# First-hop accumulation table split into even and odd copies that are summed when the second hop loads them

A Trainium2 kernel in raw Bass, reviewed for correctness before it was run.

## The reference

~~~python
import numpy as np
import jax
import jax.numpy as jnp
def _softmax(x, axis=-1):
    return jax.nn.softmax(x, axis=axis)
def _gelu(x):
    return jax.nn.gelu(x, approximate=True)
def _silu(x):
    return jax.nn.silu(x)
def _sigmoid(x):
    return jax.nn.sigmoid(x)
def _layernorm(x, axis=-1, eps=1e-05):
    m = jnp.mean(x, axis=axis, keepdims=True)
    v = jnp.var(x, axis=axis, keepdims=True)
    return (x - m) / jnp.sqrt(v + eps)
def _scatter_add(tgt, idx, src, axis=0):
    return tgt.at[idx].add(src)
def _segment_sum(src, seg, n):
    return jax.ops.segment_sum(src, seg, n)
kernel_name = 'mk_gnn_preln_d4_gnn_r64_25ff53'
def setup_inputs(seed: int=0):
    np.random.seed(seed)
    _w = jnp.asarray
    def _rec_inputs():
        import jax
        import jax.numpy as jnp
        _gk = jax.random.key(seed)
        x = -0.000202 + 1 * jax.random.normal(jax.random.fold_in(_gk, 1), (100000, 64), jnp.float32)
        src = jax.random.randint(jax.random.fold_in(_gk, 2), (50000,), 0, 100000, jnp.int32)
        dst = jax.random.randint(jax.random.fold_in(_gk, 3), (50000,), 0, 100000, jnp.int32)
        _o = jnp.argsort(dst, stable=True)
        src = src[_o]
        dst = dst[_o]
        edge_attr_32 = 0.000216709 + 1.00012 * jax.random.normal(jax.random.fold_in(_gk, 12), (50000, 32), jnp.float32)
        edge_weight = jax.random.uniform(jax.random.fold_in(_gk, 14), (50000,), jnp.float32, 0.0, 1)
        return (x, src, dst, edge_attr_32, edge_weight)
    x, src, dst, edge_attr_32, edge_weight = _rec_inputs()
    def _L0_gnn_setup():
        import jax, jax.numpy as jnp
        import numpy as np
        N_NODES = 100000
        def _spmm(edge_index, edge_weight, x):
            dst, src = (edge_index[0], edge_index[1])
            msgs = edge_weight[:, None] * x[src]
            return jax.ops.segment_sum(msgs, dst, num_segments=N_NODES)
        key = jax.random.key(seed)
        k1, k2, k3, k4 = jax.random.split(key, 4)
        N, E, D = (N_NODES, 50000, 64)
        features = jax.random.normal(k1, (N, D), dtype=jnp.float32)
        edge_weight = jax.random.uniform(k2, (E,), dtype=jnp.float32)
        dst = jax.random.randint(k3, (E,), 0, N)
        src = jax.random.randint(k4, (E,), 0, N)
        edge_index = jnp.stack([dst, src]).astype(jnp.int64)
        return {'features': features, 'edge_weight': edge_weight, 'edge_index': edge_index, 'degree': 2}
    _L0_gnn_all = _L0_gnn_setup()
    _L0_gnn_in = {k: v for k, v in _L0_gnn_all.items() if k in ()}
    del _L0_gnn_all
    def _L1_gnn_setup():
        import jax, jax.numpy as jnp
        import numpy as np
        N = 100000
        M = 25000
        IN_C = 64
        OUT_C = 64
        key = jax.random.key(seed)
        k1, k2, k3 = jax.random.split(key, 3)
        x = jax.random.normal(k1, (N, IN_C), dtype=jnp.float32)
        edge_index = jax.random.randint(k2, (2, M), 0, N, dtype=jnp.int64)
        limit = np.sqrt(6.0 / (IN_C + OUT_C))
        W = jax.random.uniform(k3, (IN_C, OUT_C), dtype=jnp.float32, minval=-limit, maxval=limit)
        b = jnp.zeros((OUT_C,), dtype=jnp.float32)
        return {'x': x, 'edge_index': edge_index, 'W': W, 'b': b}
    _L1_gnn_all = _L1_gnn_setup()
    _L1_gnn_in = {k: v for k, v in _L1_gnn_all.items() if k in ('W', 'b')}
    del _L1_gnn_all
    def _L2_gnn_setup():
        import jax, jax.numpy as jnp
        import numpy as np
        N_NODES = 100000
        N_EDGES = 25000
        DIM = 64
        key = jax.random.key(seed)
        k1, k2, k3, k4 = jax.random.split(key, 4)
        x = jax.random.normal(k1, (N_NODES, DIM), dtype=jnp.float32)
        edge_index = jax.random.randint(k2, (2, N_EDGES), 0, N_NODES, dtype=jnp.int64)
        W1 = jax.random.normal(k3, (DIM, DIM), dtype=jnp.float32) * 0.05
        b1 = jnp.zeros((DIM,), dtype=jnp.float32)
        W2 = jax.random.normal(k4, (DIM, DIM), dtype=jnp.float32) * 0.05
        b2 = jnp.zeros((DIM,), dtype=jnp.float32)
        return {'x': x, 'edge_index': edge_index, 'W1': W1, 'b1': b1, 'W2': W2, 'b2': b2}
    _L2_gnn_all = _L2_gnn_setup()
    _L2_gnn_in = {k: v for k, v in _L2_gnn_all.items() if k in ('W1', 'b1', 'W2', 'b2')}
    del _L2_gnn_all
    def _L3_gnn_setup():
        import jax, jax.numpy as jnp
        import numpy as np
        N_NODES = 50000
        N_EDGES = 12500
        D_NODE = 64
        D_EDGE = 32
        D_HID = 128
        def _mlp(x, W1, b1, W2, b2):
            return jax.nn.relu(x @ W1 + b1) @ W2 + b2
        key = jax.random.key(seed)
        ks = jax.random.split(key, 12)
        inp = {'nodes': jax.random.normal(ks[0], (N_NODES, D_NODE), dtype=jnp.float32), 'row': jax.random.randint(ks[1], (N_EDGES,), 0, N_NODES, dtype=jnp.int32), 'col': jax.random.randint(ks[2], (N_EDGES,), 0, N_NODES, dtype=jnp.int32), 'edge_features': jax.random.normal(ks[3], (N_EDGES, D_EDGE), dtype=jnp.float32)}
        d_in_msg = 2 * D_NODE + D_EDGE
        inp['mW1'] = jax.random.normal(ks[4], (d_in_msg, D_HID), dtype=jnp.float32) / np.sqrt(d_in_msg)
        inp['mb1'] = jnp.zeros((D_HID,), dtype=jnp.float32)
        inp['mW2'] = jax.random.normal(ks[5], (D_HID, D_NODE), dtype=jnp.float32) / np.sqrt(D_HID)
        inp['mb2'] = jnp.zeros((D_NODE,), dtype=jnp.float32)
        d_in_upd = 2 * D_NODE
        inp['uW1'] = jax.random.normal(ks[6], (d_in_upd, D_HID), dtype=jnp.float32) / np.sqrt(d_in_upd)
        inp['ub1'] = jnp.zeros((D_HID,), dtype=jnp.float32)
        inp['uW2'] = jax.random.normal(ks[7], (D_HID, D_NODE), dtype=jnp.float32) / np.sqrt(D_HID)
        inp['ub2'] = jnp.zeros((D_NODE,), dtype=jnp.float32)
        return inp
    _L3_gnn_all = _L3_gnn_setup()
    _L3_gnn_in = {k: v for k, v in _L3_gnn_all.items() if k in ('mW1', 'mb1', 'mW2', 'mb2', 'uW1', 'ub1', 'uW2', 'ub2')}
    del _L3_gnn_all
    return {'x': x, 'src': src, 'dst': dst, 'edge_attr_32': edge_attr_32, 'edge_weight': edge_weight, 'L1_gnn_W': _L1_gnn_in['W'], 'L1_gnn_b': _L1_gnn_in['b'], 'L2_gnn_W1': _L2_gnn_in['W1'], 'L2_gnn_b1': _L2_gnn_in['b1'], 'L2_gnn_W2': _L2_gnn_in['W2'], 'L2_gnn_b2': _L2_gnn_in['b2'], 'L3_gnn_mW1': _L3_gnn_in['mW1'], 'L3_gnn_mb1': _L3_gnn_in['mb1'], 'L3_gnn_mW2': _L3_gnn_in['mW2'], 'L3_gnn_mb2': _L3_gnn_in['mb2'], 'L3_gnn_uW1': _L3_gnn_in['uW1'], 'L3_gnn_ub1': _L3_gnn_in['ub1'], 'L3_gnn_uW2': _L3_gnn_in['uW2'], 'L3_gnn_ub2': _L3_gnn_in['ub2']}
def reference(x, src, dst, edge_attr_32, edge_weight, L1_gnn_W, L1_gnn_b, L2_gnn_W1, L2_gnn_b1, L2_gnn_W2, L2_gnn_b2, L3_gnn_mW1, L3_gnn_mb1, L3_gnn_mW2, L3_gnn_mb2, L3_gnn_uW1, L3_gnn_ub1, L3_gnn_uW2, L3_gnn_ub2):
    import jax
    import jax.numpy as jnp
    def _L0_gnn_ref(features, edge_weight, edge_index, degree):
        import jax, jax.numpy as jnp
        import numpy as np
        N_NODES = 100000
        def _spmm(edge_index, edge_weight, x):
            dst, src = (edge_index[0], edge_index[1])
            msgs = edge_weight[:, None] * x[src]
            return jax.ops.segment_sum(msgs, dst, num_segments=N_NODES)
        x = features
        for _ in range(degree):
            x = _spmm(edge_index, edge_weight, x)
        return x
    def _L1_gnn_ref(x, edge_index, W, b):
        import jax, jax.numpy as jnp
        import numpy as np
        N = 100000
        M = 25000
        IN_C = 64
        OUT_C = 64
        h = x @ W
        n = x.shape[0]
        row, col = (edge_index[0], edge_index[1])
        loop = jnp.arange(n, dtype=edge_index.dtype)
        row = jnp.concatenate([row, loop])
        col = jnp.concatenate([col, loop])
        w = jnp.ones(row.shape[0], dtype=h.dtype)
        deg = jax.ops.segment_sum(w, col, num_segments=n)
        deg_inv_sqrt = deg ** (-0.5)
        deg_inv_sqrt = jnp.where(jnp.isinf(deg_inv_sqrt), 0.0, deg_inv_sqrt)
        norm = deg_inv_sqrt[row] * w * deg_inv_sqrt[col]
        msgs = norm[:, None] * h[row]
        out = jax.ops.segment_sum(msgs, col, num_segments=n)
        return out + b
    def _L2_gnn_ref(x, edge_index, W1, b1, W2, b2):
        import jax, jax.numpy as jnp
        import numpy as np
        N_NODES = 100000
        N_EDGES = 25000
        DIM = 64
        src = edge_index[0]
        dst = edge_index[1]
        agg = jax.ops.segment_sum(x[src], dst, num_segments=x.shape[0])
        h = x + agg
        h = jax.nn.relu(h @ W1.T + b1)
        out = h @ W2.T + b2
        return out
    def _L3_gnn_ref(nodes, row, col, edge_features, mW1, mb1, mW2, mb2, uW1, ub1, uW2, ub2):
        import jax, jax.numpy as jnp
        import numpy as np
        N_NODES = 50000
        N_EDGES = 12500
        D_NODE = 64
        D_EDGE = 32
        D_HID = 128
        def _mlp(x, W1, b1, W2, b2):
            return jax.nn.relu(x @ W1 + b1) @ W2 + b2
        msg_in = jnp.concatenate([nodes[row], nodes[col], edge_features], axis=-1)
        messages = _mlp(msg_in, mW1, mb1, mW2, mb2)
        aggregated = jax.ops.segment_sum(messages, col, num_segments=nodes.shape[0])
        upd_in = jnp.concatenate([nodes, aggregated], axis=-1)
        return _mlp(upd_in, uW1, ub1, uW2, ub2)
    edge_index = jnp.stack([src, dst])
    h = jnp.maximum(_layernorm(x, axis=-1), 0.0)
    x = x + _L0_gnn_ref(h, edge_weight, edge_index, 2)
    h = jnp.maximum(_layernorm(x, axis=-1), 0.0)
    x = x + _L1_gnn_ref(h, edge_index, L1_gnn_W, L1_gnn_b)
    h = jnp.maximum(_layernorm(x, axis=-1), 0.0)
    x = x + _L2_gnn_ref(h, edge_index, L2_gnn_W1, L2_gnn_b1, L2_gnn_W2, L2_gnn_b2)
    h = jnp.maximum(_layernorm(x, axis=-1), 0.0)
    x = x + _L3_gnn_ref(h, src, dst, edge_attr_32, L3_gnn_mW1, L3_gnn_mb1, L3_gnn_mW2, L3_gnn_mb2, L3_gnn_uW1, L3_gnn_ub1, L3_gnn_uW2, L3_gnn_ub2)
    return x
_drawn_inputs = setup_inputs
def setup_inputs(seed=0):
    import zlib
    import numpy as np
    out = dict(_drawn_inputs(seed))
    spreads = {'L1_gnn_b': (0.0, 0.1),
     'L2_gnn_b1': (0.0, 0.37),
     'L2_gnn_b2': (0.0, 0.1),
     'L3_gnn_mb1': (0.0, 0.361),
     'L3_gnn_mb2': (0.0, 0.1),
     'L3_gnn_ub1': (0.0, 0.1),
     'L3_gnn_ub2': (0.0, 0.1)}
    factors = {}
    for name, (base, spread) in spreads.items():
        noise = np.random.default_rng([zlib.crc32(name.encode()), seed]).standard_normal(out[name].shape)
        drawn = base * np.exp(spread * noise) if base else spread * noise
        out[name] = jnp.asarray(drawn.astype(out[name].dtype))
    for name, factor in factors.items():
        out[name] = (out[name] * factor).astype(out[name].dtype)
    return out
~~~

## The kernel before

This version passed the check below.

Parts that the change does not touch are left out, as marked.

~~~python
from contextlib import ExitStack
import concourse.bass as bass
from concourse import mybir
P = 128
N = 100000
E = 50000
D = 64
DE = 32
DH = 128
EC = -(-E // P)
T = EC + 1
ELAST = E - (P - 1) * EC
G = 14
U = T // G
STEPS = U // 2
NU = -(-N // (P * G))
DSTEPS = NU // 2
BETWEEN = 2
W = G * D
HB = G // 2
C = D + 1
ROWS = P * T
PIECES = 25
KEYS = 3 + EC
SC = 1000
SG = 17
SCALE = 1.0 / (1 << 16)
BIG = float(1 << 20)
SPLIT = 16
EDGE_LOADS = 17
ATTR_ROWS = 400
EPS = 1e-5
# ... lines 33 to 37 left out
ALU = mybir.AluOpType
ACT = mybir.ActivationFunctionType
X = mybir.AxisListType.X
# ... lines 41 to 111 left out
def gnn(nc, x, src, dst, edge_attr, edge_weight, W1g, b1g, W2a, b2a, W2b, b2b, mW1, mb1, mW2, mb2, uW1, ub1,
        uW2, ub2, out):
    ctx = ExitStack()
    with ctx:
        def sb(name, shape, dt=F32):
            return ctx.enter_context(nc.sbuf_tensor(name, shape, dt))
        def sem(name):
            return ctx.enter_context(nc.semaphore(name))
        def dram(name, shape):
            return nc.dram_tensor(name, shape, F32, kind="Internal").ap()
        tables = [dram(f"table{k}", [ROWS + P, D]) for k in range(2)]
        hop = dram("hop", [ROWS + 4 * P, D])
        xu = dram("xu", [ROWS + N + 4 * P, D])
        x1 = xu[ROWS:ROWS + N, :]
        suffix = dram("suffix", [ROWS, D])
        key_rows = dram("key_rows", [U, G, P])
        xs1, xs2 = (dram(f"xs{k}", [P, T * D]) for k in (1, 2))
        dst_s, src_s = (nc.dram_tensor(n, [E, 1], I32, kind="Internal").ap() for n in ("dst_sorted", "src_sorted"))
        weight_s, attr_s = dram("weight_sorted", [E, 1]), dram("attr_sorted", [E, DE])
        ms1, hs2 = dram("ms1", [P, T * D]), dram("hs2", [P, T * D])
        def rows(t):
# ... lines 133 to 250 left out
        tp = [ctx.enter_context(nc.psum_tensor(f"tp{b}", [P, 1024], F32)) for b in range(2)]
        mm = [ctx.enter_context(nc.psum_tensor(f"mm{b}", [P, 1024], F32)) for b in range(2)]
# ... lines 253 to 270 left out
        def stat(q, k):
            return st[q][:, k, :].unsqueeze(2).broadcast_to([P, G, D])
        s_passed = sem("waits_passed")
        s_const = sem("constants_ready")
        s_pad = sem("padding_written")
# ... lines 276 to 302 left out
        s_dense = [sem(f"dense_rows_stored{q}") for q in range(2)]
        s_phase = sem("dve_phase_done")
        s_head = sem("head_sums_gathered")
        s_span = sem("span_sums_in_psum")
        s_fix = sem("span_sums_ready")
        s_fixed = sem("table_complete")
        s_final = sem("final_scattered")
        s_bias = sem("bias_parts_ready")
        s_pick = sem("pick_ready")
        s_hop_init = sem("hop_cleared")
        s_x1_init = sem("x1_started")
        HALF = [range(0, 8), range(8, G)]
        s_own = sem("dve_prep_own")
        s_fixpart = sem("first_node_sums_ready")
        WEIGHTS = 12 + 4 + 4 * 3 + 4
        B2K = [0, 1]
        def per_unit(*names):
            return [(n, b) for n in names for b in B2K]
        class Phase:
# ... lines 322 to 353 left out
        LANES = range(2)
# ... lines 355 to 383 left out
        for k in range(2):
            sums = per_unit("m") if k == 0 else [("m", b, q) for b in B2K for q in range(HB)]
            f = Phase(f"hop{k}", [("l", B2K)] if k == 0 else [], per_unit("m"),
                      picked=per_half if k == 0 else None, compared=per_half,
                      merged=sums, sums=sums, slot=per_unit("i") if k == 1 else None,
                      in_free=per_unit("x") if k == 1 else None)
            f.reached = Signal(sem(f"hop{k}_reached"), per_half) if k == 0 else None
            f.key_row = Signal(sem(f"hop{k}_key_row"), per_column) if k == 0 else None
            f.counted = Signal(sem(f"hop{k}_counted"), per_column) if k == 0 else None
            f.got = [sem(f"hop{k}_gathered{b}") for b in B2K] if k == 0 else None
            f.load = [sem(f"hop{k}_loaded{b}") for b in B2K] if k == 1 else None
            f.keys = [sem(f"hop{k}_keys_loaded{b}") for b in B2K] if k == 1 else None
            f.added = sem(f"hop{k}_added") if k == 0 else [sem(f"hop{k}_added_{n}") for n in ("even", "odd")]
            hops.append(f)
        sp_ = []
        for k in range(2):
            v = per_unit("v") if k == 1 else None
            v_back = v[::-1] if k == 1 else None
            f = Phase(f"s{k}", [("l", B2K)], v_back, turned=v_back, copied=v_back, product=v, taken=v,
                      ga_free=per_unit("g")[::-1] if k == 1 else None,
                      state_ready=per_unit("x"), acc_ready=per_unit("a"))
            f.got = [sem(f"s{k}_gathered{b}") for b in B2K]
# ... lines 406 to 409 left out
        T_EARLY = ("vd", "ef", "ud", "us", "d1", "d2", "d3", "s3", "h3", "x", "g")
        T_TURNED = per_unit("m0", "m1", "vd", "ef", "us", "ud", "u0", "u1")
        T_MLP = per_unit("m0", "m1", "us", "ud", "u0", "u1")
# ... lines 413 to 453 left out
            return (2 * i + b) * (P * G)
        def ecol(i, b):
            return (2 * i + b) * G
        def tcol(i, b):
            return (U - 1 - b) * G - 2 * G * i
        def pair_sums(b, g):
            bank = (HB * b + g // 2) % 4
            at = bank % 2 * 512 + g % 2 * D
            return tp[bank // 2][:, at:at + D]
        def added1(i, b):
            return [(s, 32 * (HB * i + (0 if b else n))) for s, n in zip(hops[1].added, (-3, -4))]
        def tunit(i, b):
            return U - 1 - b - 2 * i
        @block.sync
        def _(sp):
            after = Settled(sp, s_passed)
            n = (P - 1) * EC
            def load_edges(dst, src, edge_weight, loaded):
                def rows_of(t, s, p0, p1, at):
                    sp.dma_start(t[p0:p1, 0:EC], s[at:at + (p1 - p0) * EC].rearrange("(p c) -> p c", c=EC)).then_inc(loaded, 16)
# ... lines 474 to 499 left out
            for j, v in enumerate((b1g, b2b, mb2, ub2)):
                for p in range(3):
                    c = C if j in (BG, B2) else D
                    sp.dma_start(bias_f[p:p + 1, j, 0:HB * c].rearrange("p (r d) -> p r d", d=c)[:, :, 0:D],
                                 v.rearrange("(p r d) -> p r d", p=1, r=1).broadcast_to([1, HB, D])).then_inc(s_weights, 16)
            with nc.allow_non_contiguous_dma(reason="bias columns"):
                for o, v in ((bcol[lo, 0:1], b2a), (bcol[hi, 0:1], b2a), (bcol[:, 1:2], mb1), (bcol[:, 2:3], ub1)):
                    sp.dma_start(o, v.rearrange("(d p) -> d p", p=1)).then_inc(s_weights, 16)
            w = G * DE
            cleared = hop[0:ROWS, :].rearrange("(p c) d -> p (c d)", p=P).rearrange("p (k w) -> p k w", w=w)
            sp.dma_start(cleared, zeros[:, 0:w].unsqueeze(1).broadcast_to([P, T * D // w, w])).then_inc(s_hop_init, 16)
            for t, end, s in ((hop, ROWS, s_hop_init), (xu, ROWS + N, s_x1_init)):
                sp.dma_start(t[end:end + 4 * P, :].rearrange("(p a) d -> p (a d)", p=P), zeros[:, 0:4 * D]).then_inc(s, 16)
            for t in tables:
                sp.dma_start(t[ROWS:ROWS + P, :], zeros[:, 0:D]).then_inc(s_cleared, 16)
            def long_rows(t):
                return t.rearrange("(a b) d -> a (b d)", a=ATTR_ROWS)
            after.wait_ge(s_order, 1)
            unsorted = sp.value_load(unsorted_i[0:1, 0:1])
            with sp.If(unsorted > 0):
                with sp.Fori(0, E // SC) as j:
                    after.wait_ge(s_chunk_free, j + 1)
                    sp.dma_start(chunk_i, dst.rearrange("(a n) -> a n", a=1)[:, bass.ds(j * SC, SC)]
                                 .broadcast_to([P, SC])).then_inc(s_chunk, 16)
                after.wait_ge(s_sorted, 4 * 16 * EC)
                sp.sem_inc(s_attr, 16)
# ... lines 526 to 528 left out
            def key_load(u, b):
                sp.dma_start(key_row_of[b], key_rows[bass.ds(u, 1), :, :].rearrange("u g m -> u (g m)")
                             .broadcast_to([P, G * P])).then_inc(hops[1].keys[b], 16)
            sp.wait_ge(s_krow, 4)
            sp.dma_start(key_rows.rearrange("u g m -> g u m"), krow.rearrange("g (u m) -> g u m", m=P)).then_inc(s_krow, 16)
            for u in range(U):
                i, b = u // 2, u % 2
                sp.wait_ge(hops[0].got[b], 16 * G * (i + 1))
                sp.dma_start(rows(xu)[:, ecol(i, b) * D:ecol(i, b) * D + W], flat(ga[b])).then_inc(s_kept[b], 16)
                if u < PIECES:
                    at = slice(u * N // PIECES, (u + 1) * N // PIECES)
                    sp.dma_start(x1[at, :], x[at, :]).then_inc(s_x1_init, 16)
            sp.wait_ge(s_krow, 4 + 16)
            sp.wait_ge(*hops[0].picked.at(STEPS - 1, ("k", 1, 1)))
            for b in B2K:
                key_load(tunit(0, b), b)
            def hop_load(i, b):
                sp.dma_start(flat(hin[b]), rows(hop)[:, bass.ds(tcol(i, b) * D, W)]).then_inc(hops[1].load[b], 16)
            def hop_loads(i):
                for b in B2K:
                    after.wait_ge(*hops[1].in_free.at(i, ("x", b)))
                    hop_load(i + 1, b)
                    after.wait_ge(*hops[1].compared.at(i, ("k", b, 1)))
                    key_load(tunit(i + 1, b), b)
            sp.wait_ge(s_ends, 16)
            for b in B2K:
                hop_load(0, b)
            hop_loads(0)
            with sp.Fori(1, STEPS - 1) as i:
                hop_loads(i)
            def node_rows(t, i, q):
                return t[bass.ds(drow(i, q), P * G), :].rearrange("(p g) d -> p g d", g=G)
            def dense_load(j, q):
                sp.dma_start(full(lane_x[q]), node_rows(x1, j, q)).then_inc(dn_load[q], 16)
            def dense_next(j, q):
                if j is not None and not (isinstance(j, int) and j == DSTEPS - 1):
# ... lines 565 to 572 left out
            def source_load(i, b):
                for t, s in ((xin, xs1), (hin, ms1)):
                    sp.dma_start(flat(t[b]), s[:, bass.ds(ecol(i, b) * D, W)]).then_inc(sp_[1].load[b], 16)
            def source_state(k, i, b):
                f, at = sp_[k], bass.ds(ecol(i, b) * D, W)
# ... lines 578 to 581 left out
            def source_sums(k, i, b):
                f, at = sp_[k], bass.ds(ecol(i, b) * D, W)
                after.wait_ge(*f.acc_ready.at(i, ("a", b)))
                sp.dma_start(rows(tables[k])[:, at], flat(acc[b])).then_inc(f.stored[b], 16)
            def tail(i, b, c):
                n = (P - 1) * EC
                left = ELAST - c if isinstance(c, int) else G
                w = max(0, min(G, left))
                if w:
                    sp.dma_start(ef[b][P - 1:P, 0:w, :],
                                 attr_s[n:E, :].rearrange("(p c) d -> p (c d)", p=1)[:, bass.ds(c * DE, w * DE)]
                                 .rearrange("p (c d) -> p c d", d=DE)).then_inc(tt.load[b], 16)
                else:
                    sp.dma_start(ef[b][P - 1:P, :, :],
                                 zeros[P - 1:P, 0:G * DE].rearrange("p (c d) -> p c d", d=DE)).then_inc(tt.load[b], 16)
            def edge_rows(i, b):
                n = (P - 1) * EC
# ... lines 599 to 601 left out
                for p0, p1 in ((0, P - SPLIT), (P - SPLIT, P - 1)):
                    sp.dma_start(ef[b][p0:p1, 0:w, :],
                                 attr_s[p0 * EC:p1 * EC, :].rearrange("(p c) d -> p (c d)", c=EC)[:, bass.ds(c * DE, w * DE)]
                                 .rearrange("p (c d) -> p c d", d=DE)).then_inc(tt.load[b], 16)
                tail(i, b, c)
            def t_load(i, b):
                at = bass.ds(tcol(i, b) * D, W)
                for t, s in ((xin, xs2), (hin, hs2), (a3, rows(tables[0]))):
                    sp.dma_start(flat(t[b]), s[:, at]).then_inc(tt.load[b], 16)
                after.wait_ge(*tt.gx_free.at(i - 1, ("g", b)))
                for t, s in ((a4, rows(tables[1])), (gx, rows(xu))):
                    sp.dma_start(flat(t[b]), s[:, at]).then_inc(tt.load_x[b], 16)
                edge_rows(i, b)
            def first_rows():
                for q in LANES:
                    after.wait_ge(s_dense[q], 16 * DSTEPS)
                after.wait_ge(s_fixed, 32)
                after.wait_ge(s_ends, 32)
                after.wait_ge(s_attr, 16)
                for b in B2K:
                    at = bass.ds(tcol(0, b) * D, W)
                    sp.dma_start(flat(gx[b]), rows(xu)[:, at]).then_inc(tt.load_x[b], 16)
                    sp.dma_start(flat(a3[b]), rows(tables[0])[:, at]).then_inc(tt.load[b], 16)
                    edge_rows(0, b)
            def first_rest():
                for b in B2K:
                    after.wait_ge(tt.load_x[b], 16)
                    sp.dma_start(flat(a4[b]), rows(tables[1])[:, bass.ds(tcol(0, b) * D, W)]).then_inc(tt.load_x[b], 16)
                for b in B2K:
                    after.wait_ge(tt.load[b], 16 * 4)
                    for t, s in ((hin, hs2), (xin, xs2)):
                        sp.dma_start(flat(t[b]), s[:, bass.ds(tcol(0, b) * D, W)]).then_inc(tt.load[b], 16)
            def one_pass(k, i, first, j, l, between=None):
                if k == 1 and isinstance(i, int) and i == STEPS - 1:
# ... lines 636 to 690 left out
        def _(pool):
            after = Settled(pool, s_passed)
            nc.gpsimd.memset(zeros[:, :], 0.0).then_inc(s_pad, 1)
            for t, v in ((dst_i, N), (nxt_i, N), (prv_i, -1), (src_i, 0), (kn_i, N)):
                nc.gpsimd.memset(t[:, :], v).then_inc(s_pad, 1)
# ... lines 696 to 723 left out
            with pool.If(pool.value_load(unsorted_i[0:1, 0:1]) > 0):
# ... lines 725 to 732 left out
                with pool.Fori(0, EC // SG) as i:
# ... lines 734 to 737 left out
                    for g in range(SG):
                        nc.gpsimd.indirect_dma_start(
                            attr_slot[:, g, :], None, edge_attr, bass.IndirectOffsetOnAxis(number_slot[:, g:g + 1], 0),
                            bounds_check=edges_max, oob_is_err=False).then_inc(s_attr_got, 16)
                    after.wait_ge(s_attr_got, 16 * SG * i + 16 * SG)
                    for o, t in ((dst_s, dst_slot), (src_s, src_slot), (weight_s, weight_slot), (attr_s, attr_slot)):
                        for g in range(SG):
                            nc.gpsimd.indirect_dma_start(
                                o, bass.IndirectOffsetOnAxis(rank_slot[:, g:g + 1], 0),
                                t[:, g, :] if t is attr_slot else t[:, g:g + 1], None,
                                bounds_check=edges_max, oob_is_err=False).then_inc(s_sorted, 16)
                    after.wait_ge(s_sorted, 4 * 16 * SG * i + 4 * 16 * SG)
            def slot_copy(o, i_):
                return nc.gpsimd.tensor_copy(o, i_).then_inc(s_slot, 1)
            def gather(o, table, idx, s, columns=range(G)):
                for g in columns:
                    nc.gpsimd.indirect_dma_start(
                        o[:, g, :], None, table, bass.IndirectOffsetOnAxis(idx[:, g:g + 1], 0)).then_inc(s, 16)
            after.wait_ge(s_node, 1)
            base = 0
            hop_max, all_max = pool.to_reg(ROWS + 4 * P - 1), pool.to_reg(ROWS + N + 4 * P - 1)
            f = hops[0]
            for b in B2K:
                slot_copy(isl[b][:, :], dstc_i[:, b * G:b * G + G])
                after.wait_ge(s_slot, base + b + 1)
                gather(ga[b], x, isl[b], f.got[b])
            base += 2
            after.wait_ge(s_hop_init, 32)
            def hop0(i, more_steps=True):
                for b in B2K:
                    after.wait_ge(*f.sums.at(i, ("m", b)))
                    after.wait_ge(s_index, 2 * i + b + 1)
                    if more_steps:
                        after.wait_ge(s_kept[b], 16 * (i + 1))
                    for q in range(HB):
                        if not (isinstance(i, int) and i == 0 and b == 0 and q == 0):
                            after.wait_ge(f.added, 32 * ((2 * i + b) * HB + q))
                        for g in (2 * q, 2 * q + 1):
                            nc.gpsimd.indirect_dma_start(
                                hop, bass.IndirectOffsetOnAxis(osl[b][:, g:g + 1], 0), acc[b][:, g, :], None,
                                bounds_check=hop_max, oob_is_err=True, compute_op=ALU.add).then_inc(f.added, 16)
                        if more_steps:
                            gather(ga[b], x, isl[b], f.got[b], (2 * q, 2 * q + 1))
            hop0(0)
            with pool.Fori(1, STEPS - 1) as i:
                hop0(i)
            hop0(STEPS - 1, False)
            after.wait_ge(f.added, 16 * G * U)
            def fix_border(table, index, limit, n):
                nc.gpsimd.indirect_dma_start(hsum[:, :], None, table, bass.IndirectOffsetOnAxis(index[:, EC:T], 0),
                                             bounds_check=limit, oob_is_err=False).then_inc(s_head, 16)
                after.wait_ge(s_head, 16 * n)
                pool.dma_start(rows(table)[:, EC * D:T * D], hsum[:, :]).then_inc(s_ends, 16)
                after.wait_ge(s_ends, 16 * n)
            after.wait_ge(s_ptr, 1)
            fix_border(hop, ptr_i, hop_max, 1)
            for b in B2K:
                after.wait_ge(s_kept[b], 16 * STEPS)
            after.wait_ge(s_x1_init, (PIECES + 1) * 16)
            def hop1(i, first):
                f = hops[1]
                for b in B2K:
                    after.wait_ge(*f.slot.at(i, ("i", b)))
                    for q in range(HB):
                        after.wait_ge(*f.sums.at(i, ("m", b, q)))
                        if not (first and b == 0 and q < 2):
                            after.wait_ge(f.added[(HB * b + q) % 2], 32 * (HB * i + (HB * b + q) // 2))
                        for g in (2 * q, 2 * q + 1):
                            nc.gpsimd.indirect_dma_start(
                                xu, bass.IndirectOffsetOnAxis(osl[b][:, g:g + 1], 0), acc[b][:, g, :], None,
                                bounds_check=all_max, oob_is_err=True,
                                compute_op=ALU.add).then_inc(f.added[(HB * b + q) % 2], 16)
            steps(pool, STEPS, hop1)
            for s in hops[1].added:
                after.wait_ge(s, 32 * HB * STEPS)
            fix_border(xu, u_i, all_max, 2)
            after.wait_ge(s_cleared, 2 * 16)
            for k, f in enumerate(sp_):
                if k == 0:
                    table, index = xu, u_i
                else:
                    table, index = tables[k - 1], ptr_i
                    for b in B2K:
                        after.wait_ge(sp_[0].kept[b], 2 * 16 * STEPS)
                def body(i, first):
# ... lines 823 to 836 left out
                nc.gpsimd.indirect_dma_start(hsum[:, :], None, tables[k], bass.IndirectOffsetOnAxis(head_i[:, :], 0),
                                             bounds_check=rows_max, oob_is_err=False).then_inc(s_head, 16)
                after.wait_ge(s_fix, k + 1)
                nc.gpsimd.indirect_dma_start(tables[k], bass.IndirectOffsetOnAxis(head_i[:, :], 0), fix[:, 0:D], None,
                                             bounds_check=rows_max, oob_is_err=False).then_inc(s_fixed, 16)
                pool.dma_start(rows(tables[k])[:, EC * D:T * D], fix[:, D:2 * D]).then_inc(s_fixed, 16)
                after.wait_ge(s_fixed, 32 * (k + 1))
            def t_gather(i, first=False):
# ... lines 845 to 851 left out
            def t_scatter(i, first=False):
                for b in B2K:
# ... lines 854 to 856 left out
                    for g in range(G):
                        nc.gpsimd.indirect_dma_start(
                            out, bass.IndirectOffsetOnAxis(osl[b][:, g:g + 1], 0), acc[b][:, g, :], None,
                            bounds_check=nodes_max, oob_is_err=False).then_inc(tt.written[b], 16)
            for q in LANES:
                after.wait_ge(s_dense[q], 16 * DSTEPS)
# ... lines 863 to 874 left out
            nc.gpsimd.indirect_dma_start(hsum[:, :], None, suffix, bass.IndirectOffsetOnAxis(tail_i[:, :], 0),
                                         bounds_check=rows_max, oob_is_err=False).then_inc(s_head, 16)
            after.wait_ge(s_border, 5)
            nc.gpsimd.indirect_dma_start(out, bass.IndirectOffsetOnAxis(brd_i[:, :], 0), fix[:, 0:D], None,
                                         bounds_check=nodes_max, oob_is_err=False).then_inc(s_final, 16)
        @block.tensor
        def _(pe):
# ... lines 882 to 996 left out
            def hop1(i, first):
                f = hops[1]
                for b in B2K:
                    pe.wait_ge(*f.rows.at(i, ("m", b)))
                    if first:
                        pe.wait_ge(*hops[0].sums.at(STEPS - 1, ("m", b)))
                    else:
                        pe.wait_ge(*f.sums.at(i - 1, ("m", b, HB - 1)))
                    for q in range(HB):
                        if q in (0, len(HALF[0]) // 2):
                            pe.wait_ge(*f.compared.at(i, ("k", b, int(q > 0))))
                        for g in (2 * q, 2 * q + 1):
                            o, mine = pair_sums(b, g), (g % 2) * P
# ... lines 1010 to 1042 left out
            def dense_wide(j, n, q):
# ... lines 1044 to 1046 left out
                if n == "odd":
                    pe.wait_ge(*dn.hidden.at(j, ("even", q)))
                else:
                    pe.wait_ge(*dn.copied.at(j, ("h2" if n == "h2" else "h3", q)))
                weights = w2a[:, :] if n == "h2" else u1s[:, int(n == "odd"), :]
                product(mm[q], weights, lane_v[q], q, None, dn.product, (n, q))
            def dense_back(j, n, q):
# ... lines 1054 to 1059 left out
                else:
                    pe.wait_ge(*dn.hidden.at(j, ("odd", q)))
                    by_row(mm[q], [flat(lane_z[q]), flat(lane_v[q])], u2[:, :], BU, dn.second, (n, q))
            def source_turn(i, b, first):
                f = sp_[1]
                pe.wait_ge(*f.rows.at(i, ("v", b)))
                if not first:
                    pe.wait_ge(*f.taken.at(i - 1, ("v", b)))
                turn(tp[b], [flat(us[b])[:, j * P:j * P + P] for j in range(HB)], f.turned, ("v", b))
            def source_product(i, b):
                f = sp_[1]
                pe.wait_ge(*f.copied.at(i, ("v", b)))
                by_pair(tp[b], flat(vt[b]), wg[:, :], BG, f.product, ("v", b))
            def sums_span(k):
                pe.wait_ge(*sp_[k].acc_ready.at(STEPS - 1, ("a", 1)))
                pe.wait_ge(s_head, 16 * (k + 3))
                span(k, acc[1][:, EC - 1 - T + G, :], hsum[:, :])
            def one_pass(k, i, first, j, l, between=None):
                dense_wide(l, "h2", 1)
                dense_back(l, "h2", 1)
                dense_turn(l, "h2", 0)
                if k == 1:
                    source_turn(i, 1, first)
                dense_wide(l, "h2", 0)
                if k == 1:
# ... lines 1085 to 1201 left out
                    product(mm[b], w2a[:, :], vt[b], b, None, tt.product, ("us", b))
                for b in B2K:
                    pe.wait_ge(*tt.hidden.at(0, ("us", b)))
                    by_pair(mm[b], flat(zz[b]), w2b[:, :], B2, tt.second, ("us", b))
            first_step()
            last_pass(0, first=True)
            for i in range(1, STEPS - 1):
                last_pass(i)
            last_pass(STEPS - 1, more_steps=False)
            pe.wait_ge(s_head, 16 * 5)
            pe.wait_ge(*tt.taken.at(STEPS - 1, ("u1", 0)))
            span(2, hsum[:, :], cc[1][:, 0, 2 * D:3 * D])
            pe.wait_ge(s_border, 1)
            nc.tensor.transpose(tp[0][:, 0:P], brd[:, D:3 * D], ident[:, :]).then_inc(s_bpe, 1)
            pe.wait_ge(s_border, 2)
            nc.tensor.matmul(mm[0][:, 0:P], u1[:, :], bz[:, 0:P], start=True, stop=True).then_inc(s_bpe, 1)
            pe.wait_ge(s_border, 4)
            nc.tensor.matmul(tp[1][:, 0:D], rows3[:, :], bias[:, BU, 0:D], start=True, stop=False)
            nc.tensor.matmul(tp[1][:, 0:D], bz[:, P:2 * P], u2[:, :], start=False, stop=True).then_inc(s_bpe, 1)
        @block.scalar
        def _(act):
# ... lines 1223 to 1247 left out
            def hop0(i, first):
                f = hops[0]
                for b in B2K:
# ... lines 1251 to 1258 left out
                                             bias=key_high[:, column], scale=-1.0, accum_out=at_most[b][:, g:g + 1])
                        nc.scalar.activation(sign_out[:, 2 * (g % 2) + 1, 0:EC], tp[1][:, at + 3:at + KEYS], ACT.Sign,
                                             bias=key_low[:, column], scale=-1.0, accum_out=below[b][:, g:g + 1])
                        f.counted.raise_by(nc.scalar.copy(found3[b][:, g, :], tp[1][:, at:at + 3]), ("g", b, g))
                    if not (first and b == 0):
                        ln_squares(f, i, [b], "l", xc)
                        ln_stds(f, i, [b], "l")
                    act.wait_ge(*f.merged.at(i, ("m", b)))
                    if not first:
                        act.wait_ge(f.added, 16 * G * (2 * i - 1 + b))
                    f.sums.raise_by(nc.scalar.copy(flat(acc[b]), tp[0][:, 0:W]), ("m", b))
            steps(act, STEPS, hop0)
            act.wait_ge(s_ptr, 1)
            act.wait_ge(s_ptr, 1)
            nc.scalar.activation(dis_s[:, :], tmp[:, :], ACT.Sqrt, bias=one[:, 0:1]).then_inc(s_root, 1)
            nc.scalar.activation(dis_d[:, :], cnt[:, :], ACT.Sqrt, bias=one[:, 0:1]).then_inc(s_root, 1)
            def hop1(i, first):
                f = hops[1]
                for b in B2K:
                    if first:
                        act.wait_ge(hops[0].added, 16 * G * U)
                    else:
                        for s, n in added1(i, b):
                            act.wait_ge(s, n)
                    for q in range(HB):
                        act.wait_ge(*f.merged.at(i, ("m", b, q)))
                        for g in (2 * q, 2 * q + 1):
                            act.sem_inc(s_passed, 1)
                            t = nc.scalar.activation(acc[b][:, g, :], pair_sums(b, g), ACT.Copy,
                                                     scale=keep_f[:, bass.ds(tcol(i, b) + g, 1)])
                        f.sums.raise_by(t, ("m", b, q))
            steps(act, STEPS, hop1)
# ... lines 1291 to 1468 left out
        def _(dve):
            V = nc.vector
# ... lines 1471 to 1589 left out
            dve.sem_inc(s_prep, 1)
            def layer_norm(own, f, i, n, lanes, xs, hs, ready=None, scale=None, final=None, before=None, centre=None):
                marks = {}
                centre = centre or xs
# ... lines 1594 to 1675 left out
            def hop0(i, first):
# ... lines 1677 to 1679 left out
                for b in B2K:
# ... lines 1681 to 1716 left out
                    p7 = own.did(V.scalar_tensor_tensor(tmp[:, at], n, 0.5, c, ALU.mult, ALU.add))
                    own.wait(p3, p4, p7)
                    dve.sem_inc(s_passed, 1)
                    p8 = own.did(V.tensor_tensor(c, has_f[:, at], dup_f[:, at], ALU.is_gt))
                    own.wait(p6, p8)
                    p9 = own.did(V.tensor_tensor(k0, k0, c, ALU.mult))
                    own.wait(p9)
                    dve.sem_inc(s_passed, 1)
                    if not first:
                        dve.wait_ge(f.added, 16 * G * (2 * i + b - 1))
                        dve.sem_inc(s_passed, 1)
                    own.wait(own.did(V.tensor_tensor(osl[b][:, :], k0, spare0[:, :], ALU.add)))
                    if more_steps:
                        own.wait(next_in)
                    dve.sem_inc(s_passed, 1)
                    dve.sem_inc(s_index, 1)
            hop0(0, True)
            centre_weights()
            with dve.Fori(1, STEPS - 1) as i:
# ... lines 1736 to 1749 left out
            dve.sem_inc(s_ptr, 1)
            own = Own(dve, hops[1].dve)
            def hop1(i, first):
                f = hops[1]
                own.step(i)
                descending = range(G - 1, -1, -1)
                for b in B2K:
                    if first:
                        dve.wait_ge(*hops[0].merged.at(STEPS - 1, ("m", b)))
                        dve.wait_ge(hops[0].added, 16 * G * U)
                    else:
                        dve.wait_ge(*f.merged.at(i - 1, ("m", b, HB - 1)))
                        for s, n in added1(i, b):
                            dve.wait_ge(s, n)
                    dve.sem_inc(s_passed, 1)
                    at = bass.ds(tcol(i, b), G)
                    mine = own.did(V.tensor_copy(key_slot[b][:, :], key[:, at]))
                    prev = None if first and b == 0 else xin[1 - b][:, 0, :]
                    dve.wait_ge(f.load[b], 16 * (i + 1))
                    dve.sem_inc(s_passed, 1)
                    before = [f.in_free.at(i, ("x", 0))] if b else [] if first else [f.in_free.at(i - 1, ("x", 1))]
                    running(own, i, b, lambda g: xin[b][:, g, :], prev, 0, lambda g: hin[b][:, g, :], more, tcol(i, b),
                            before, descending, final=lambda ins: f.in_free.raise_by(ins, ("x", b)))
                    own.wait(f.in_free.at(i, ("x", b)))
                    dve.sem_inc(s_passed, 1)
                    f.rows.raise_by(V.tensor_tensor(full(us[b]), full(xin[b]), cols(wt, tcol(i, b)), ALU.mult), ("m", b))
                    own.wait(mine)
                    for q in range(HB):
                        half = int(q >= len(HALF[0]) // 2)
                        if q == 0:
                            dve.wait_ge(f.keys[b], 16 * (i + 1))
# ... lines 1781 to 1867 left out
            def source_sum(own, i, b):
                f = sp_[1]
                own.wait((f.got[b], 16 * G * (i + 1)), (f.load[b], 32 * (i + 1)))
                f.ga_free.raise_by(V.tensor_tensor(full(us[b]), full(hin[b]), full(ga[b]), ALU.add), ("g", b))
            def source_scale(own, i, b):
# ... lines 1873 to 1923 left out
            def sums_span(k):
                dve.wait_ge(s_span, k + 1)
                V.tensor_tensor(fix[:, 0:D], tp[0][:, 0:D], hsum[:, :], ALU.add).then_inc(s_fixpart, 1)
                dve.wait_ge(s_fixpart, k + 1)
                V.tensor_copy(fix[:, D:2 * D], tp[0][:, D:2 * D]).then_inc(s_fix, 1)
                dve.wait_ge(s_fix, k + 1)
                dve.sem_inc(s_phase, 1)
# ... lines 1931 to 2010 left out
            def last_pass(i, first=False, more_steps=True):
# ... lines 2012 to 2051 left out
                if more_steps:
# ... lines 2053 to 2055 left out
                    for b in B2K:
                        own.wait(hd[b], (tt.load[b], 16 * 6 * (j + 1)))
                        hd[b] = own.did(V.tensor_tensor(full(xw[b]), full(xw[b]), full(a3[b]), ALU.add))
                    for b in B2K:
# ... lines 2060 to 2184 left out
            def first_step():
# ... lines 2186 to 2188 left out
                hd = layer_norm(own, tt, 0, "d1", B2K, [full(gx[b]) for b in B2K], [full(xw[b]) for b in B2K],
                                [[(tt.load_x[b], 16)] for b in B2K], scale=lambda b: dis_d[:, bass.ds(tcol(0, b), G)],
                                before=lambda b: dve.wait_ge(sp_[1].kept[b], 16 * 2 * STEPS))
                sums_span(1)
                for b in B2K:
                    own.wait(hd[b], (tt.load[b], 16 * 4))
                    hd[b] = own.did(V.tensor_tensor(full(xw[b]), full(xw[b]), full(a3[b]), ALU.add))
                for b in B2K:
# ... lines 2197 to 2293 left out
_INS = ["x", "src", "dst", "edge_attr_32", "edge_weight", "L1_gnn_W", "L1_gnn_b", "L2_gnn_W1", "L2_gnn_b1",
        "L2_gnn_W2", "L2_gnn_b2", "L3_gnn_mW1", "L3_gnn_mb1", "L3_gnn_mW2", "L3_gnn_mb2", "L3_gnn_uW1",
        "L3_gnn_ub1", "L3_gnn_uW2", "L3_gnn_ub2"]
def kernel(**inputs):
# ... lines 2298 to 2302 left out
    for name in _INS:
# ... lines 2304 to 2306 left out
        args.append(nc.dram_tensor(f"in_{name}", a.shape, mybir.dt.from_np(a.dtype), kind="ExternalInput").ap())
    args.append(nc.dram_tensor("out_x", (N, D), F32, kind="ExternalOutput").ap())
# ... lines 2309 to 2312 left out
~~~

## The change

The first hop scatter-adds every pair of columns into one DRAM table, so each pair must wait for the previous pair's read-modify-write to land. This version keeps two tables and sends alternate pairs to each, with one completion semaphore per table, so two pairs can be in flight. The second hop loads both tables, one into `hin` and one into the idle `ga` buffers, and the Vector engine adds them before the running sum. Border rows are repaired in both tables, and later semaphore thresholds shift to match.

~~~diff
--- before.py
+++ after.py
@@ -119,9 +119,9 @@
             return ctx.enter_context(nc.semaphore(name))
         def dram(name, shape):
             return nc.dram_tensor(name, shape, F32, kind="Internal").ap()
         tables = [dram(f"table{k}", [ROWS + P, D]) for k in range(2)]
-        hop = dram("hop", [ROWS + 4 * P, D])
+        hop = [dram(f"hop_{n}", [ROWS + 4 * P, D]) for n in ("even", "odd")]
         xu = dram("xu", [ROWS + N + 4 * P, D])
         x1 = xu[ROWS:ROWS + N, :]
         suffix = dram("suffix", [ROWS, D])
         key_rows = dram("key_rows", [U, G, P])
@@ -308,9 +308,9 @@
         s_fixed = sem("table_complete")
         s_final = sem("final_scattered")
         s_bias = sem("bias_parts_ready")
         s_pick = sem("pick_ready")
-        s_hop_init = sem("hop_cleared")
+        s_hop_init = [sem(f"hop_{n}_cleared") for n in ("even", "odd")]
         s_x1_init = sem("x1_started")
         HALF = [range(0, 8), range(8, G)]
         s_own = sem("dve_prep_own")
         s_fixpart = sem("first_node_sums_ready")
@@ -392,9 +392,9 @@
             f.counted = Signal(sem(f"hop{k}_counted"), per_column) if k == 0 else None
             f.got = [sem(f"hop{k}_gathered{b}") for b in B2K] if k == 0 else None
             f.load = [sem(f"hop{k}_loaded{b}") for b in B2K] if k == 1 else None
             f.keys = [sem(f"hop{k}_keys_loaded{b}") for b in B2K] if k == 1 else None
-            f.added = sem(f"hop{k}_added") if k == 0 else [sem(f"hop{k}_added_{n}") for n in ("even", "odd")]
+            f.added = [sem(f"hop{k}_added_{n}") for n in ("even", "odd")]
             hops.append(f)
         sp_ = []
         for k in range(2):
             v = per_unit("v") if k == 1 else None
@@ -459,10 +459,10 @@
         def pair_sums(b, g):
             bank = (HB * b + g // 2) % 4
             at = bank % 2 * 512 + g % 2 * D
             return tp[bank // 2][:, at:at + D]
-        def added1(i, b):
-            return [(s, 32 * (HB * i + (0 if b else n))) for s, n in zip(hops[1].added, (-3, -4))]
+        def added_back(k, i, b):
+            return [(s, 32 * (HB * i + (0 if b else n))) for s, n in zip(hops[k].added, (-3, -4))]
         def tunit(i, b):
             return U - 1 - b - 2 * i
         @block.sync
         def _(sp):
@@ -505,11 +505,12 @@
             with nc.allow_non_contiguous_dma(reason="bias columns"):
                 for o, v in ((bcol[lo, 0:1], b2a), (bcol[hi, 0:1], b2a), (bcol[:, 1:2], mb1), (bcol[:, 2:3], ub1)):
                     sp.dma_start(o, v.rearrange("(d p) -> d p", p=1)).then_inc(s_weights, 16)
             w = G * DE
-            cleared = hop[0:ROWS, :].rearrange("(p c) d -> p (c d)", p=P).rearrange("p (k w) -> p k w", w=w)
-            sp.dma_start(cleared, zeros[:, 0:w].unsqueeze(1).broadcast_to([P, T * D // w, w])).then_inc(s_hop_init, 16)
-            for t, end, s in ((hop, ROWS, s_hop_init), (xu, ROWS + N, s_x1_init)):
+            for t, s in zip(hop, s_hop_init):
+                cleared = t[0:ROWS, :].rearrange("(p c) d -> p (c d)", p=P).rearrange("p (k w) -> p k w", w=w)
+                sp.dma_start(cleared, zeros[:, 0:w].unsqueeze(1).broadcast_to([P, T * D // w, w])).then_inc(s, 16)
+            for t, end, s in ((hop[0], ROWS, s_hop_init[0]), (hop[1], ROWS, s_hop_init[1]), (xu, ROWS + N, s_x1_init)):
                 sp.dma_start(t[end:end + 4 * P, :].rearrange("(p a) d -> p (a d)", p=P), zeros[:, 0:4 * D]).then_inc(s, 16)
             for t in tables:
                 sp.dma_start(t[ROWS:ROWS + P, :], zeros[:, 0:D]).then_inc(s_cleared, 16)
             def long_rows(t):
@@ -542,17 +543,19 @@
             sp.wait_ge(*hops[0].picked.at(STEPS - 1, ("k", 1, 1)))
             for b in B2K:
                 key_load(tunit(0, b), b)
             def hop_load(i, b):
-                sp.dma_start(flat(hin[b]), rows(hop)[:, bass.ds(tcol(i, b) * D, W)]).then_inc(hops[1].load[b], 16)
+                for o, t in ((hin[b], hop[0]), (ga[b], hop[1])):
+                    sp.dma_start(flat(o), rows(t)[:, bass.ds(tcol(i, b) * D, W)]).then_inc(hops[1].load[b], 16)
             def hop_loads(i):
                 for b in B2K:
                     after.wait_ge(*hops[1].in_free.at(i, ("x", b)))
                     hop_load(i + 1, b)
                     after.wait_ge(*hops[1].compared.at(i, ("k", b, 1)))
                     key_load(tunit(i + 1, b), b)
-            sp.wait_ge(s_ends, 16)
+            sp.wait_ge(s_ends, 32)
             for b in B2K:
+                sp.wait_ge(s_kept[b], 16 * STEPS)
                 hop_load(0, b)
             hop_loads(0)
             with sp.Fori(1, STEPS - 1) as i:
                 hop_loads(i)
@@ -615,9 +618,9 @@
             def first_rows():
                 for q in LANES:
                     after.wait_ge(s_dense[q], 16 * DSTEPS)
                 after.wait_ge(s_fixed, 32)
-                after.wait_ge(s_ends, 32)
+                after.wait_ge(s_ends, 48)
                 after.wait_ge(s_attr, 16)
                 for b in B2K:
                     at = bass.ds(tcol(0, b) * D, W)
                     sp.dma_start(flat(gx[b]), rows(xu)[:, at]).then_inc(tt.load_x[b], 16)
@@ -761,37 +764,46 @@
                 slot_copy(isl[b][:, :], dstc_i[:, b * G:b * G + G])
                 after.wait_ge(s_slot, base + b + 1)
                 gather(ga[b], x, isl[b], f.got[b])
             base += 2
-            after.wait_ge(s_hop_init, 32)
             def hop0(i, more_steps=True):
                 for b in B2K:
                     after.wait_ge(*f.sums.at(i, ("m", b)))
                     after.wait_ge(s_index, 2 * i + b + 1)
                     if more_steps:
                         after.wait_ge(s_kept[b], 16 * (i + 1))
                     for q in range(HB):
-                        if not (isinstance(i, int) and i == 0 and b == 0 and q == 0):
-                            after.wait_ge(f.added, 32 * ((2 * i + b) * HB + q))
+                        odd = (HB * b + q) % 2
+                        if isinstance(i, int) and i == 0 and b == 0 and q < 2:
+                            after.wait_ge(s_hop_init[odd], 32)
+                        else:
+                            after.wait_ge(f.added[odd], 32 * (HB * i + (HB * b + q) // 2))
                         for g in (2 * q, 2 * q + 1):
                             nc.gpsimd.indirect_dma_start(
-                                hop, bass.IndirectOffsetOnAxis(osl[b][:, g:g + 1], 0), acc[b][:, g, :], None,
-                                bounds_check=hop_max, oob_is_err=True, compute_op=ALU.add).then_inc(f.added, 16)
+                                hop[odd], bass.IndirectOffsetOnAxis(osl[b][:, g:g + 1], 0), acc[b][:, g, :], None,
+                                bounds_check=hop_max, oob_is_err=True, compute_op=ALU.add).then_inc(f.added[odd], 16)
                         if more_steps:
                             gather(ga[b], x, isl[b], f.got[b], (2 * q, 2 * q + 1))
             hop0(0)
             with pool.Fori(1, STEPS - 1) as i:
                 hop0(i)
             hop0(STEPS - 1, False)
-            after.wait_ge(f.added, 16 * G * U)
+            for s in f.added:
+                after.wait_ge(s, 32 * HB * STEPS)
             def fix_border(table, index, limit, n):
                 nc.gpsimd.indirect_dma_start(hsum[:, :], None, table, bass.IndirectOffsetOnAxis(index[:, EC:T], 0),
                                              bounds_check=limit, oob_is_err=False).then_inc(s_head, 16)
                 after.wait_ge(s_head, 16 * n)
                 pool.dma_start(rows(table)[:, EC * D:T * D], hsum[:, :]).then_inc(s_ends, 16)
                 after.wait_ge(s_ends, 16 * n)
             after.wait_ge(s_ptr, 1)
-            fix_border(hop, ptr_i, hop_max, 1)
+            for t, o in ((hop[0], hsum[:, :]), (hop[1], fix[:, 0:D])):
+                nc.gpsimd.indirect_dma_start(o, None, t, bass.IndirectOffsetOnAxis(ptr_i[:, EC:T], 0),
+                                             bounds_check=hop_max, oob_is_err=False).then_inc(s_head, 16)
+            after.wait_ge(s_head, 32)
+            for t, o in ((hop[0], hsum[:, :]), (hop[1], fix[:, 0:D])):
+                pool.dma_start(rows(t)[:, EC * D:T * D], o).then_inc(s_ends, 16)
+            after.wait_ge(s_ends, 32)
             for b in B2K:
                 after.wait_ge(s_kept[b], 16 * STEPS)
             after.wait_ge(s_x1_init, (PIECES + 1) * 16)
             def hop1(i, first):
@@ -809,9 +821,9 @@
                                 compute_op=ALU.add).then_inc(f.added[(HB * b + q) % 2], 16)
             steps(pool, STEPS, hop1)
             for s in hops[1].added:
                 after.wait_ge(s, 32 * HB * STEPS)
-            fix_border(xu, u_i, all_max, 2)
+            fix_border(xu, u_i, all_max, 3)
             after.wait_ge(s_cleared, 2 * 16)
             for k, f in enumerate(sp_):
                 if k == 0:
                     table, index = xu, u_i
@@ -1071,9 +1083,9 @@
                 pe.wait_ge(*f.copied.at(i, ("v", b)))
                 by_pair(tp[b], flat(vt[b]), wg[:, :], BG, f.product, ("v", b))
             def sums_span(k):
                 pe.wait_ge(*sp_[k].acc_ready.at(STEPS - 1, ("a", 1)))
-                pe.wait_ge(s_head, 16 * (k + 3))
+                pe.wait_ge(s_head, 16 * (k + 4))
                 span(k, acc[1][:, EC - 1 - T + G, :], hsum[:, :])
             def one_pass(k, i, first, j, l, between=None):
                 dense_wide(l, "h2", 1)
                 dense_back(l, "h2", 1)
@@ -1207,9 +1219,9 @@
             last_pass(0, first=True)
             for i in range(1, STEPS - 1):
                 last_pass(i)
             last_pass(STEPS - 1, more_steps=False)
-            pe.wait_ge(s_head, 16 * 5)
+            pe.wait_ge(s_head, 16 * 6)
             pe.wait_ge(*tt.taken.at(STEPS - 1, ("u1", 0)))
             span(2, hsum[:, :], cc[1][:, 0, 2 * D:3 * D])
             pe.wait_ge(s_border, 1)
             nc.tensor.transpose(tp[0][:, 0:P], brd[:, D:3 * D], ident[:, :]).then_inc(s_bpe, 1)
@@ -1264,9 +1276,10 @@
                         ln_squares(f, i, [b], "l", xc)
                         ln_stds(f, i, [b], "l")
                     act.wait_ge(*f.merged.at(i, ("m", b)))
                     if not first:
-                        act.wait_ge(f.added, 16 * G * (2 * i - 1 + b))
+                        for s, n in added_back(0, i, b):
+                            act.wait_ge(s, n)
                     f.sums.raise_by(nc.scalar.copy(flat(acc[b]), tp[0][:, 0:W]), ("m", b))
             steps(act, STEPS, hop0)
             act.wait_ge(s_ptr, 1)
             act.wait_ge(s_ptr, 1)
@@ -1275,11 +1288,12 @@
             def hop1(i, first):
                 f = hops[1]
                 for b in B2K:
                     if first:
-                        act.wait_ge(hops[0].added, 16 * G * U)
+                        for s in hops[0].added:
+                            act.wait_ge(s, 32 * HB * STEPS)
                     else:
-                        for s, n in added1(i, b):
+                        for s, n in added_back(1, i, b):
                             act.wait_ge(s, n)
                     for q in range(HB):
                         act.wait_ge(*f.merged.at(i, ("m", b, q)))
                         for g in (2 * q, 2 * q + 1):
@@ -1722,9 +1736,10 @@
                     p9 = own.did(V.tensor_tensor(k0, k0, c, ALU.mult))
                     own.wait(p9)
                     dve.sem_inc(s_passed, 1)
                     if not first:
-                        dve.wait_ge(f.added, 16 * G * (2 * i + b - 1))
+                        for s, m in added_back(0, i, b):
+                            dve.wait_ge(s, m)
                         dve.sem_inc(s_passed, 1)
                     own.wait(own.did(V.tensor_tensor(osl[b][:, :], k0, spare0[:, :], ALU.add)))
                     if more_steps:
                         own.wait(next_in)
@@ -1755,20 +1770,22 @@
                 descending = range(G - 1, -1, -1)
                 for b in B2K:
                     if first:
                         dve.wait_ge(*hops[0].merged.at(STEPS - 1, ("m", b)))
-                        dve.wait_ge(hops[0].added, 16 * G * U)
+                        for s in hops[0].added:
+                            dve.wait_ge(s, 32 * HB * STEPS)
                     else:
                         dve.wait_ge(*f.merged.at(i - 1, ("m", b, HB - 1)))
-                        for s, n in added1(i, b):
+                        for s, n in added_back(1, i, b):
                             dve.wait_ge(s, n)
                     dve.sem_inc(s_passed, 1)
                     at = bass.ds(tcol(i, b), G)
                     mine = own.did(V.tensor_copy(key_slot[b][:, :], key[:, at]))
                     prev = None if first and b == 0 else xin[1 - b][:, 0, :]
-                    dve.wait_ge(f.load[b], 16 * (i + 1))
-                    dve.sem_inc(s_passed, 1)
+                    dve.wait_ge(f.load[b], 32 * (i + 1))
+                    both = own.did(V.tensor_tensor(full(hin[b]), full(hin[b]), full(ga[b]), ALU.add))
                     before = [f.in_free.at(i, ("x", 0))] if b else [] if first else [f.in_free.at(i - 1, ("x", 1))]
+                    before = [both, *before]
                     running(own, i, b, lambda g: xin[b][:, g, :], prev, 0, lambda g: hin[b][:, g, :], more, tcol(i, b),
                             before, descending, final=lambda ins: f.in_free.raise_by(ins, ("x", b)))
                     own.wait(f.in_free.at(i, ("x", b)))
                     dve.sem_inc(s_passed, 1)
~~~

## The check

The check is the build for the chip, then a run in the instruction-level simulator with its race detector on. The run must end, and the outputs must be finite and agree with the reference within bounds. The ways it can end:

A. it passes
B. a data race: two accesses to the same memory (SBUF, PSUM or DRAM) that nothing orders, a PSUM bank conflict among them
C. a semaphore race: a wait that different increments can meet, or an increment or clear that is not ordered with a wait and can change what the wait sees
D. deadlock or hang: instructions wait on each other for ever, whether the build finds the cycle, the simulator stops, or the run times out
E. NaN or inf turns up in an output or on the way
F. wrong values: finite, but they differ from the reference by more than the check allows
G. a read of memory that was never written or still holds another tile's data, or an access out of bounds
H. the build refuses the kernel: no space, an operand or instruction that the hardware rules do not allow, or a check of the builder such as low-precision accumulation
I. the chip stops the program with an error

## The review, before the run

**Accumulate order on the tables.** Pair index p = `HB * b + q` runs 0..13 per step, and its parity selects the table. Even pairs are 4 in b=0 and 3 in b=1; odd pairs are 3 and 4. Each semaphore therefore rises by 7·32 = 224 per step and ends at 32·7·14 = 3136, which is `32 * HB * STEPS`. Before pair p the pool waits for `32 * (HB * i + (HB * b + q) // 2)`, exactly the earlier pairs of that parity. At i=0, p=7 the wait is 96, and odd pairs 1, 3 and 5 have run. Two accumulates from different pairs never meet in one table.

**Clearing.** Each table gets one body clear and one tail clear, 32 on its own `s_hop_init`. Pairs 0 and 1 of step 0 wait for 32 on their own table, and later pairs follow by `added`.

**`acc` and `osl` reuse.** `added_back(0, i, 0)` gives 7i−3 even and 7i−4 odd pairs, which is the end of unit (i−1, 0). For b=1 it gives 7i on both, which is the end of unit (i−1, 1). ACT and DVE wait on both semaphores. The pool issues the next same-parity pair only after the previous one has landed, so later increments cannot meet these waits early.

**`ga` reused as a load target.** The last hop0 readers are the store to `xu` and the layer norm. The store is covered by `sp.wait_ge(s_kept[b], 16 * STEPS)`, 14 stores per b. The layer norm is ordered through sums, scatters, the pool's `added` waits and `s_ends`. Hop0's own re-gather into `ga` already relies on `f.sums` for the same ordering. Inside hop1 the next load waits `in_free`, raised by the last running operation, which comes after `both`. The next gather into `ga` is in phase s0, after the pool has waited for all hop1 scatters.

**Load count.** Two DMAs of 16 per step on `hops[1].load[b]` match `32 * (i + 1)`.

**Border rows.** The two gathers bring `s_head` to 32 and the two stores bring `s_ends` to 32. SP now waits for 32. `fix_border(xu, u_i, all_max, 3)` makes both 48, matching `first_rows`. The head gathers reach 64 and 80, matching `16 * (k + 4)`, and the final gather reaches 96, matching `16 * 6`.

**`fix` as staging.** It is next written by DVE in `sums_span(0)`, after `s_span`, after PE's `s_head` wait of 64, which the pool issues long after `s_ends` 32. That is ordered. With `oob_is_err=False`, an out-of-range pointer would leave part of `fix` unwritten. However, `ptr_i` also indexes the smaller `tables[0]` in phase s1 through the source gathers, so its values should lie within `ROWS + P`, inside `hop_max`.

**Numerics.** Repairing each border row separately and then adding is linear, so only fp32 summation order changes. Unscattered rows are zero in both tables.

**In-place add.** `both` has two same-shaped SBUF inputs starting at partition 0, like `source_sum`. The removed `sem_inc(s_passed, 1)` has no visible waiter, and `source_sum` likewise follows its waits with a static operation. `own.did` is called once per b in every step, so the per-step count stays uniform.

**Least trusted place.** `before = [both, *before]` relies on the body of `running`, which is not shown. In the first step with b=0, `prev` is None and this list used to be empty. If the wait were skipped on that path, the first read of `hin` would race `both`. Elsewhere tokens and semaphore pairs mix freely in `own.wait`, so a plain `own.wait(*before)` is much the likelier form. Smaller doubts are an unseen old threshold, a name made local by the new `s, m` or `s, n` loops, and two more semaphores against the limit.

Chances: A 0.80, B 0.06, C 0.02, D 0.03, E 0.01, F 0.03, G 0.02, H 0.03, I 0.00.

Forecast: A

## The result

The version passed the check. It also gave the right result on a Trainium2 chip.

## Why

**Two accumulates never overlap across pairs in one table.** The pool picks the table with `odd = (HB * b + q) % 2` and waits on that table's own semaphore: `after.wait_ge(f.added[odd], 32 * (HB * i + (HB * b + q) // 2))`. With HB = 7 there are 14 pairs per step, 7 of each parity. At i = 0, b = 1, q = 0 the pair index is 7. The wait is 96, which is odd pairs 1, 3 and 5 at 32 each, exactly the earlier odd ones.

The Trainium skill's page "DMA: Bandwidth & Descriptors" says that nothing holds the bytes between an accumulate's read and its write, so another write landing in between is lost. Taking parity from `q` alone would have broken the formula, because HB is odd: parity must carry on from b = 0 into b = 1.

**First use of each table.** Each table gets two clears of 16 on its own `s_hop_init`. Both first pairs wait with `after.wait_ge(s_hop_init[odd], 32)`, under `q < 2`. Leaving that guard at `q == 0` would have let pair 1 wait for `f.added[1]` at 0, so it would have started without waiting for its table's clear.

**Reuse of `acc` and `osl`.** ACT and DVE wait on both semaphores through `added_back(0, i, b)`. For b = 0 the counts are 7i−3 even and 7i−4 odd pairs. Unit b = 0 holds four even and three odd pairs, so both counts end at the previous step's unit 0. For b = 1 both are 7i. Swapping −3 and −4 would have asked for one even pair too few. The pool holds back the next pair of a parity until the last has landed, so no later increment can meet these counts early.

**`ga` as the second load target.** The last stores out of `ga` are fenced by `sp.wait_ge(s_kept[b], 16 * STEPS)`, 14 stores per buffer. Without that line, the only printed waits on `s_kept` would have been the pool's. The pool takes its own final `s_kept` wait only after the border stores that release SP. In later trips, `in_free` follows the running sum, and that follows `both`.

**The add before the running sum.** The DVE waits for `32 * (i + 1)`, two loads of 16 per step. Left at `16 * (i + 1)`, the wait could have passed with one or both loads unfinished. `before = [both, *before]` hands the add's completion to `running`. The race detector reported nothing there, the first trip included.

**Shifted thresholds.** `s_head` now goes 32, 48, 64, 80, 96, and `s_ends` goes 32, 48. The waits follow: `32`, `fix_border(xu, u_i, all_max, 3)`, `16 * (k + 4)`, `16 * 6` and `after.wait_ge(s_ends, 48)`. With `16 * (k + 3)` left in place, PE's wait at k = 0 would have been met by the gather for `xu`, before the head sums reached `hsum`.

**`fix` as staging.** Both border stores finish at `s_ends` 32. In the printed code DVE next writes `fix` in `sums_span`, behind PE's wait for `s_head` 64, which the pool reaches later.

**Values.** The running sum is linear, so adding two zero-started tables changes only fp32 summation order. That stayed within the bound.

The slips named above were not run. The evidence does not settle why the two columns inside one pair are safe in one table. The earlier version issued them the same way, and some of the lines that build `osl` are left out.

## On a chip

Two accumulating DMAs in flight on the same bytes can lose an addend on silicon, a hazard that the Trainium skill's page "DMA: Bandwidth & Descriptors" reports as measured on trn2. The code keeps successive pairs in separate tables, and the Trainium2 run gave the right result; that does not cover every timing.

## The review in hindsight

The forecast was right. The deciding step was the parity count: "Before pair p the pool waits for `32 * (HB * i + (HB * b + q) // 2)`, exactly the earlier pairs of that parity." It was worked out at p = 7, where an odd HB is most likely to upset it. Following every printed `s_head` and `s_ends` threshold to its new value closed the other likely fault.

The place marked as least trusted, `before = [both, *before]`, held.

One argument was incomplete, though its conclusion held. "The removed `sem_inc(s_passed, 1)` has no visible waiter" passes over `after = Settled(sp, s_passed)` and `after = Settled(pool, s_passed)`, where the semaphore is handed to a helper whose body is not printed. The comparison with `source_sum`, which follows its waits with a static operation, was the firmer ground. The accumulate order inside a pair, two columns into one table, was not discussed.

## What to carry to other kernels

When one accumulation target is split in two to let more updates fly, recount the waits per target, and test the formula where an odd count per unit flips the parity. Each target needs its own clear fenced before its own first use. Every semaphore that gains an increment needs all its later absolute thresholds moved, including those on other engines. For a buffer borrowed for the second load, check that each reader and writer of the earlier phase, on any engine or queue, is ordered before the load.
